# A change to a kernel

A Trainium2 kernel in raw Bass. Each change is traced through the code before it is run; then its result is given, and at the end why.

## The inputs

From the reference program:

~~~python
kernel_name = 'mk_adaln_d1_jaxref_r4_3e44fa'
_drawn_inputs = setup_inputs
def setup_inputs(seed: int=0):
    np.random.seed(seed)
    _w = jnp.asarray
    def _L0_attn_setup():
        import jax, jax.numpy as jnp
        import numpy as np
        DIM = 256
        HEADS = 16
        HEAD_DIM = DIM // HEADS
        ROPE_BASE = 500000.0
        SCALE = HEAD_DIM ** (-0.5)
        def _rope_cos_sin(T, dtype=jnp.float32):
            inv_freq = 1.0 / ROPE_BASE ** (jnp.arange(0, HEAD_DIM, 2, dtype=jnp.float32) / HEAD_DIM)
            t = jnp.arange(T, dtype=jnp.float32)
            freqs = t[:, None] * inv_freq[None, :]
            emb = jnp.concatenate([freqs, freqs], axis=-1)
            return (jnp.cos(emb).astype(dtype), jnp.sin(emb).astype(dtype))
        def _rotate_half(x):
            x1, x2 = jnp.split(x, 2, axis=-1)
            return jnp.concatenate([-x2, x1], axis=-1)
        def _apply_rope(x, cos, sin):
            return x * cos + _rotate_half(x) * sin
        key = jax.random.key(seed)
        k1, k2, k3 = jax.random.split(key, 3)
        B, T = (4, 1024)
        x = jax.random.normal(k1, (B, T, DIM), dtype=jnp.float32)
        W_qkv = jax.random.normal(k2, (DIM, 3 * DIM), dtype=jnp.float32) * DIM ** (-0.5)
        W_out = jax.random.normal(k3, (DIM, DIM), dtype=jnp.float32) * DIM ** (-0.5)
        return {'x': x, 'W_qkv': W_qkv, 'W_out': W_out}
    _L0_attn_in = _L0_attn_setup()
    def _L0_ffn_setup():
        import jax, jax.numpy as jnp
        import numpy as np
        E = 8
        K = 2
        CF = 1.25
        key = jax.random.key(seed)
        kx, kr, kg, ku, kd = jax.random.split(key, 5)
        D, F = (256, 1024)
        x = jax.random.normal(kx, (4, 512, D), dtype=jnp.float32)
        router_w = 0.02 * jax.random.normal(kr, (E, D), dtype=jnp.float32)
        wg = jax.random.normal(kg, (E, D, F), dtype=jnp.float32) / np.sqrt(D)
        wu = jax.random.normal(ku, (E, D, F), dtype=jnp.float32) / np.sqrt(D)
        wd = jax.random.normal(kd, (E, F, D), dtype=jnp.float32) / np.sqrt(F)
        return {'x': x, 'router_w': router_w, 'wg': wg, 'wu': wu, 'wd': wd}
    _L0_ffn_in = _L0_ffn_setup()
    _L0_c = _w((lambda *s: np.random.randn(*s).astype(np.float32) * 0.05)(2, 256))
    _L0_wmod = _w((lambda *s: np.random.randn(*s).astype(np.float32) * 0.05)(256, 6 * 256) * 256 ** (-0.5))
    _d = {'L0_attn_x': _L0_attn_in['x'], 'L0_attn_W_qkv': _L0_attn_in['W_qkv'], 'L0_attn_W_out': _L0_attn_in['W_out'], 'L0_ffn_router_w': _L0_ffn_in['router_w'], 'L0_ffn_wg': _L0_ffn_in['wg'], 'L0_ffn_wu': _L0_ffn_in['wu'], 'L0_ffn_wd': _L0_ffn_in['wd'], 'L0_c': _L0_c, 'L0_wmod': _L0_wmod}
    _x0 = _d['L0_attn_x']
    _d['L0_attn_x'] = jax.random.normal(jax.random.fold_in(jax.random.key(seed), 1), (2, 2048, 256), dtype=_x0.dtype)
    del _x0
    return _d
def setup_inputs(seed=0):
    import zlib
    import numpy as np
    out = dict(_drawn_inputs(seed))
    spreads = {}
    factors = {'L0_attn_W_qkv': 7.195, 'L0_attn_W_out': 6.558}
    for name, (base, spread) in spreads.items():
        noise = np.random.default_rng([zlib.crc32(name.encode()), seed]).standard_normal(out[name].shape)
        drawn = base * np.exp(spread * noise) if base else spread * noise
        out[name] = jnp.asarray(drawn.astype(out[name].dtype))
    for name, factor in factors.items():
        out[name] = (out[name] * factor).astype(out[name].dtype)
    return out
~~~

## The kernel

This version passes the check below. Parts that the changes do not touch are left out, as marked.

~~~python
from contextlib import ExitStack
import concourse.bass as bass
from concourse import mybir
P = 128
F32, F32R = mybir.dt.float32, mybir.dt.float32r
BF16, I32 = mybir.dt.bfloat16, mybir.dt.int32
ALU = mybir.AluOpType
ACT = mybir.ActivationFunctionType
AX = mybir.AxisListType.X
B, T, D = 2, 2048, 256
H, HD = 16, 16
HALF = HD // 2
N = B * T
NT = N // P
TB = NT // B
KC = D // P
HC = H // KC
E, TOPK, F = 8, 2, 1024
CAP = int(1.25 * N / E)
CT = CAP // P
XG = -(-CT // 2)
FC = F // P
HCAP = CAP // 2
WU = 5 * P + P
LAG = TB + 2
LN_EPS, DEN_EPS, TOPW_EPS, GATE_MIN = 1e-5, 1e-6, 1e-6, 0.25
TOP_BIT = 29
SEARCH = 6
NV = 5
XF = 4
FAR = 1 << 20
class Step:
    def __init__(self, k, j, rep):
        self.k, self.j, self.rep = k, j, rep
    def t(self, off):
        return self.k * 2 + (self.j + off)
    def par(self, off):
        return (self.j + off) % 2
    def half(self, off):
        return self.k + (self.j + off) // 2
def wait(eng, sem, value):
    if isinstance(value, int) and value <= 0:
        return
    assert isinstance(value, int) or bass.sinput_min_value(value) > 0
    eng.wait_ge(sem, value)
def wait_apart(eng, sem, value, apart):
    wait(eng, sem, value)
    eng.sem_inc(apart, 1)
def steps(eng, emit, segments):
    for lo, hi, looped in segments:
        if looped:
            with eng.Fori(lo // 2, hi // 2) as k:
                emit(Step(k, 0, lo))
                emit(Step(k, 1, lo + 1))
        else:
            for s in range(lo, hi):
                emit(Step(s // 2, s % 2, s))
ATT = [(-3, 4, False), (4, TB - 2, True), (TB - 2, TB + 8, False), (TB + 8, NT - 4, True),
       (NT - 4, NT + 6, False), (NT + 6, NT + TB, True), (NT + TB, NT + TB + 7, False)]
def alone(s):
    return s.rep >= NT + 6
def stages(s):
    r = s.rep
    u = r - LAG
    on = lambda t: 0 <= t < NT
    return dict(xload=on(r + 4), stats=on(r + 3), norm=on(r + 2), trh=on(r + 1), qkv=on(r), feat=on(r - 1), kv=on(r - 2),
                qload=on(u + 1), xrload=on(u), att=on(u), proj=on(u - 1), scale2=on(u - 2), second=on(u - 3),
                trh2=on(u - 4), logit=on(u - 5))
def build_program(nc, x, w_qkv, w_out, router, wg, wu, wd, c, wmod, rope, consts, out):
# ... lines 70 to 72 left out
    h2_rows = nc.dram_tensor("h2_rows", (N, D), F32, kind="Internal").ap()
    h2_t = h2_rows.rearrange("(n p) d -> n p d", p=P)
    q_store = nc.dram_tensor("q_store", (NT, P, D), F32, kind="Internal").ap()
    mod_store = nc.dram_tensor("mod_store", (B, 4, D), F32, kind="Internal").ap()
    with ExitStack() as ctx:
        def sb(name, shape, dt=F32):
            return ctx.enter_context(nc.sbuf_tensor(name, shape, dt))
        def sem(name):
            return ctx.enter_context(nc.semaphore(name))
        bank = [ctx.enter_context(nc.psum_tensor(f"bank{i}", [P, 512], F32)) for i in range(8)]
# ... lines 83 to 88 left out
        before = sb("before", [P, P], BF16)
        ones_b = sb("ones_b", [P, P], BF16)
        ones_f = sb("ones_f", [P, P])
        zeros = sb("zeros", [1, 512], BF16)
        rope_sb = sb("rope_sb", [P, TB, 3 * HALF])
        router_sb = sb("router_sb", [E, D])
        routerT = sb("routerT", [P, KC, E])
        c_sb = sb("c_sb", [B, D])
# ... lines 97 to 101 left out
        gate_sgn = sb("gate_sgn", [B, 2, D])
        mod_all = sb("mod_all", [P, B, 4, D])
        pad = sb("pad", [1, HALF])
        half_neg = sb("half_neg", [P, 1])
# ... lines 106 to 142 left out
        w_b = [sb(f"w_b{i}", [P, B, CT]) for i in range(2)]
        w_raw = sb("w_raw", [P, FC, WU])
        w_h, w_l = sb("w_h", [P, FC, WU], F32R), sb("w_l", [P, FC, WU], F32R)
        own = ExitStack()
        def sa(name, shape, dt=F32):
            return own.enter_context(nc.sbuf_tensor(name, shape, dt))
        wmod_sb = sa("wmod_sb", [P, KC, 6 * D])
        wqkv_sb = sa("wqkv_sb", [P, KC, 3 * D])
        wout_sb = sa("wout_sb", [P, KC, D])
        wout_g = [sa(f"wout_g{b}", [P, KC, D]) for b in range(B)]
        x_in = [sa(f"x_in{i}", [P, D]) for i in range(2)]
# ... lines 154 to 185 left out
        gw = sb("gw", [P, CT, D])
        xo, yo = sb("xo", [P, CT, D]), sb("yo", [P, CT, D])
        qk_ps = bank[0][:, :]
        v_ps = bank[1][:, 0:D]
        h2T_ps = bank[6][:, 0:D]
        o_ps = bank[2][:, 0:KC * (P + HC)].rearrange("p (c n) -> p c n", c=KC)
        lg_ps = [bank[6][:, D:D + E], bank[4][:, 0:E]]
        kv_ps = bank[3][:, 0:KC * (P + 1)].rearrange("p (c n) -> p c n", c=KC)
        hT_ps = bank[4][:, 0:D].rearrange("p (c n) -> p c n", c=KC)
        qT_ps = bank[5][:, 0:D]
        oT_ps = [bank[7][:, 0:D], bank[5][:, 0:D]]
        y_ps = bank[7][:, D:2 * D]
        row_ps = (bank[2][0:B, :], bank[7][0:B, :])
        ld_c, ld_mod, ld_const, ld_w = sem("ld_c"), sem("ld_mod"), sem("ld_const"), sem("ld_w")
        ld_rest, st_mod, ld_all = sem("ld_rest"), sem("st_mod"), sem("ld_all")
        ld_x, ld_q, ld_xr = ([sem(f"{n}{i}") for i in range(2)] for n in ("ld_x", "ld_q", "ld_xr"))
        st_q, st_x2, st_h2 = ([sem(f"{n}{i}") for i in range(2)] for n in ("st_q", "st_x2", "st_h2"))
        pe_pre, act_pre, dve_pre, pool_pre = sem("pe_pre"), sem("act_pre"), sem("dve_pre"), sem("pool_pre")
        link_s, plink_s = sem("link_s"), sem("plink_s")
        bn1, ag1, stat1, pow1, scale1, norm1 = (sem(n) for n in ("bn1", "ag1", "stat1", "pow1", "scale1", "norm1"))
        tr_h, hT_d, qk_done, qkv_done, neg_d = (sem(n) for n in ("tr_h", "hT_d", "qk_done", "qkv_done", "neg_d"))
        rope_m, rope_d, v_done, exp_d, feat_d = (sem(n) for n in ("rope_m", "rope_d", "v_done", "exp_d", "feat_d"))
        tr_q, qT_d, kv_d, kvb_d, kvb_link = (sem(n) for n in ("tr_q", "qT_d", "kv_d", "kvb_d", "kvb_link"))
        o_d, dmax, drec, att_d = sem("o_d"), sem("dmax"), sem("drec"), sem("att_d")
        tr_o, oT_d, y_d, x2_d = sem("tr_o"), sem("oT_d"), sem("y_d"), sem("x2_d")
        bn2, ag2, stat2, pow2, scale2 = (sem(n) for n in ("bn2", "ag2", "stat2", "pow2", "scale2"))
        norm2, pm2, h2_d = sem("norm2"), sem("pm2"), sem("h2_d")
        tr_h2, h2T_d, lg_d, lgc = sem("tr_h2"), sem("h2T_d"), sem("lg_d"), sem("lgc")
        iota_d = sem("iota_d")
# ... lines 215 to 218 left out
        facts_d, look_d, got_d, fin_l, idx_d = (sem(n) for n in ("facts_d", "look_d", "got_d", "fin_l", "idx_d"))
        raw_a, raw_b, sp_h, sp_l = sem("raw_a"), sem("raw_b"), sem("sp_h"), sem("sp_l")
        ga_d = [sem(f"ga_d{g}") for g in range(XG)]
        trx_d, xh_d, xl_d = sem("trx_d"), sem("xh_d"), sem("xl_d")
        gu_d, silu_d, hid_d, hh_d, hl_d, dn_d = (sem(n) for n in ("gu_d", "silu_d", "hid_d", "hh_d", "hl_d", "dn_d"))
        y_tile, wb_l, wb_d = sem("y_tile"), sem("wb_l"), sem("wb_d")
        gw0_d, gw_d, xo_d, ym_d, yo_d, sc_d = (sem(n) for n in ("gw0_d", "gw_d", "xo_d", "ym_d", "yo_d", "sc_d"))
        apart = sem("apart")
        block = ctx.enter_context(nc.Block())
        @block.sync
        def _(sp):
            sp.dma_start(c_sb[:, :], c).then_inc(ld_c, 16)
            sp.dma_start(const_sb[:, :], consts).then_inc(ld_c, 16)
            sp.dma_start(x_in[0][:, :], xt[0]).then_inc(ld_x[0], 16)
            sp.dma_start(x_in[1][:, :], xt[1]).then_inc(ld_x[1], 16)
            wm = wmod.rearrange("(c p) n -> p c n", p=P)
            sp.dma_start(wmod_sb[:, :, 0:2 * D], wm[:, :, 0:2 * D]).then_inc(ld_mod, 16)
            sp.dma_start(wqkv_sb[:, :, :], w_qkv.rearrange("(c p) n -> p c n", p=P)).then_inc(ld_w, 16)
            sp.dma_start(rope_sb[:, :, :], rope.rearrange("(n p) d -> p n d", p=P)).then_inc(ld_const, 16)
            sp.dma_start(wmod_sb[:, :, 2 * D:], wm[:, :, 2 * D:]).then_inc(ld_rest, 16)
            sp.dma_start(router_sb[:, :], router).then_inc(ld_rest, 16)
            sp.dma_start(wout_sb[:, :, :], w_out.rearrange("(c p) n -> p c n", p=P)).then_inc(ld_rest, 16)
            def load_weights(e, lo, done):
                hi = lo + FC // 2
                for k in range(KC):
                    for w, at in ((wg, 0), (wu, 2 * P)):
                        src = w[e, k * P:(k + 1) * P, :].rearrange("p (f n) -> p f n", n=P)
                        sp.dma_start(w_raw[:, lo:hi, at + k * P:at + (k + 1) * P], src[:, lo:hi, :]).then_inc(done, 16)
                sp.dma_start(w_raw[:, lo:hi, 4 * P:], wd[e].rearrange("(f p) n -> p f n", p=P)[:, lo:hi, :])\
                    .then_inc(done, 16)
            def step(s):
                on = stages(s)
                if on["qload"]:
                    o = 1 - LAG
                    wait(sp, o_d, s.t(o - 1))
                    wait(sp, st_q[s.par(o)], (s.half(o) + 1) * 16)
                    sp.dma_start(q_in[s.par(o)][:, :], q_store[s.t(o)]).then_inc(ld_q[s.par(o)], 16)
                if on["xrload"]:
                    o = -LAG
                    wait(sp, x2_d, s.t(o - 1))
                    sp.dma_start(x_re[s.par(o)][:, :], xt[s.t(o)]).then_inc(ld_xr[s.par(o)], 16)
                if on["second"]:
                    o = -LAG - 3
                    wait(sp, h2_d, s.t(o + 1))
                    sp.dma_start(h2_t[s.t(o)], h2[s.par(o)][:, :]).then_inc(st_h2[s.par(o)], 16)
                if on["xload"] and s.rep >= -2:
                    wait(sp, norm1, s.t(3))
                    sp.dma_start(x_in[s.par(4)][:, :], xt[s.t(4)]).then_inc(ld_x[s.par(4)], 16)
                if on["kv"]:
                    wait(sp, qT_d, s.t(-1))
                    sp.dma_start(q_store[s.t(-2)], qT[s.par(-2)][:, :]).then_inc(st_q[s.par(-2)], 16)
                if on["proj"]:
                    o = -LAG - 1
                    wait(sp, x2_d, s.t(o + 1))
                    sp.dma_start(out_t[s.t(o)], x2[s.par(o)][:, :]).then_inc(st_x2[s.par(o)], 16)
                if s.rep == 3:
                    sp.wait_ge(dve_pre, 5)
                    sp.dma_start(mod_store, mod_row[:, :, :]).then_inc(st_mod, 16)
                if s.rep == TB - 2:
                    sp.wait_ge(st_mod, 16)
                    sp.dma_start(mod_all[:, :, :, :].rearrange("p b r d -> p (b r d)"),
                                 mod_store.rearrange("b r d -> (b r d)").partition_broadcast(P)).then_inc(ld_all, 16)
                if s.rep == TB + 2:
                    load_weights(0, 0, raw_a)
                if s.rep == TB + 3:
                    load_weights(0, FC // 2, raw_b)
            steps(sp, step, ATT)
            sp.wait_ge(sp_h, 4)
            sp.wait_ge(sp_l, 4)
            load_weights(1, 0, raw_a)
            def expert(e, last):
                if last >= 1:
                    return
                wait(sp, sp_h, e * FC + FC)
                wait(sp, sp_l, e * FC + FC)
                load_weights(e + 1, FC // 2, raw_b)
                if last == 0:
                    wait(sp, sp_h, e * FC + FC + FC // 2)
                    wait(sp, sp_l, e * FC + FC + FC // 2)
                    load_weights(e + 2, 0, raw_a)
            with sp.Fori(0, (E - 2) // 2) as k:
                expert(k * 2, 0)
# ... lines 301 to 303 left out
        def _(pool):
# ... lines 305 to 326 left out
            def step(s):
                on = stages(s)
                if on["norm"]:
                    wait(pool, stat1, s.t(3))
                    wait(pool, norm1, s.t(2))
                    nc.gpsimd.tensor_tensor(rs1[:, :], ve1[s.par(2)][:, :], half_neg[:, :], ALU.pow).then_inc(pow1, 1)
                    pool.wait_ge(pow1, s.t(3))
                    nc.gpsimd.tensor_tensor(sh1[:, :], nm1[s.par(2)][:, :], rs1[:, :], ALU.mult).then_inc(scale1, 1)
                if on["scale2"]:
                    o = -LAG - 2
                    wait(pool, stat2, s.t(o + 1))
                    wait(pool, norm2, s.t(o))
                    nc.gpsimd.tensor_tensor(rs2[:, :], ve2[s.par(o)][:, :], half_neg[:, :], ALU.pow).then_inc(pow2, 1)
                    pool.wait_ge(pow2, s.t(o + 1))
                    nc.gpsimd.tensor_tensor(sh2[:, :], nm2[s.par(o)][:, :], rs2[:, :], ALU.mult).then_inc(scale2, 1)
                if on["second"]:
                    o = -LAG - 3
                    b = (s.rep + o) // TB
                    if s.rep + o == 0:
                        pool.wait_ge(ld_all, 16)
                    wait(pool, norm2, s.t(o + 1))
                    wait(pool, h2_d, s.t(o))
                    nc.gpsimd.tensor_tensor(xm2[:, :], xn2[s.par(o)][:, :], mod_all[:, b, 2, :], ALU.mult).then_inc(pm2, 1)
                    pool.wait_ge(pm2, s.t(o + 1))
                    wait(pool, st_h2[s.par(o)], s.half(o) * 16)
                    wait(pool, tr_h2, s.t(o - 1))
                    nc.gpsimd.tensor_tensor(h2[s.par(o)][:, :], xm2[:, :], mod_all[:, b, 1, :], ALU.add)\
                        .then_inc(h2_d, 1)
                if on["qkv"]:
                    wait(pool, rope_m, s.t(1))
                    wait(pool, feat_d, s.t(-1))
                    nc.gpsimd.tensor_tensor(rot[s.par(0)][:, :], rot_a[:, :], rot_b[:, :], ALU.add).then_inc(rope_d, 1)
            steps(pool, step, ATT)
            wT = lambda a: a.rearrange("p n e -> p e n")
            pool.wait_ge(r_dve, 1)
            nc.gpsimd.tensor_copy(w_hi[:, :, :], wgt[:, :, :]).then_inc(r_pool, 1)
            pool.wait_ge(r_pool, 1)
            nc.gpsimd.tensor_tensor(w_r1[:, :, :], wgt[:, :, :], w_hi[:, :, :], ALU.subtract).then_inc(r_pool, 1)
            pool.wait_ge(r_pool, 2)
            nc.gpsimd.tensor_copy(w_mid[:, :, :], w_r1[:, :, :]).then_inc(r_pool, 1)
            pool.wait_ge(r_pool, 3)
            nc.gpsimd.tensor_tensor(w_r2[:, :, :], w_r1[:, :, :], w_mid[:, :, :], ALU.subtract).then_inc(r_pool, 1)
            pool.wait_ge(r_pool, 4)
            nc.gpsimd.tensor_copy(vals[:, :, :, 2], wT(w_hi[:, :, :])).then_inc(r_pool, 1)
            nc.gpsimd.tensor_copy(vals[:, :, :, 3], wT(w_mid[:, :, :])).then_inc(r_pool, 1)
            nc.gpsimd.tensor_copy(vals[:, :, :, 4], wT(w_r2[:, :, :])).then_inc(r_pool, 1)
            def split_low(e, f, count):
                raw = raw_a if f < FC // 2 else raw_b
                wait(pool, raw, (e + 1) * 5 * 16)
                wait(pool, sp_h, count + 1)
                nc.gpsimd.tensor_tensor(w_l[:, f, :], w_raw[:, f, :], w_h[:, f, :].bitcast(F32), ALU.subtract)\
                    .then_inc(sp_l, 1)
            for f in range(FC - 2):
                split_low(0, f, f)
            def gather(rows, dst, idx, done):
                for a in range(CT):
                    nc.gpsimd.indirect_dma_start(
                        out=dst[:, a, :], out_offset=None, in_=rows,
                        in_offset=bass.IndirectOffsetOnAxis(ap=idx[:, a:a + 1], axis=0))\
                        .then_inc(done[a // 2] if isinstance(done, list) else done, 16)
            for i in range(2):
                pool.wait_ge(st_h2[i], NT // 2 * 16)
                pool.wait_ge(st_x2[i], NT // 2 * 16)
# ... lines 390 to 415 left out
        def _(act):
# ... lines 417 to 420 left out
            def step(s):
                on = stages(s)
                if on["trh"]:
                    b = (s.rep + 1) // TB
                    if s.rep == -1:
                        act.wait_ge(dve_pre, 3)
                    wait(act, tr_h, s.t(2))
                    wait(act, qkv_done, s.t(0))
                    for k in range(KC):
                        ins = nc.scalar.activation(hT[s.par(1)][:, k, :], hT_ps[:, k, :], ACT.Identity,
                                                   bias=mod_col[:, 0, k, b:b + 1], scale=mod_col[:, 1, k, b:b + 1])
                    ins.then_inc(hT_d, 1)
                if on["norm"]:
                    wait(act, scale1, s.t(3))
                    wait(act, tr_h, s.t(2))
                    nc.scalar.activation(hn[:, :], x_in[s.par(2)][:, :], ACT.Identity, bias=sh1[:, :],
                                         scale=rs1[:, :]).then_inc(norm1, 1)
                if on["feat"]:
                    wait(act, rope_d, s.t(0))
                    wait(act, feat_d, s.t(-1))
                    nc.scalar.activation(neg[:, :], rot[s.par(-1)][:, :], ACT.Relu, scale=-1.0).then_inc(neg_d, 1)
                if on["feat"]:
                    wait(act, neg_d, s.t(0))
                    nc.scalar.activation(ex[:, :], neg[:, :], ACT.Exp, scale=-1.0).then_inc(exp_d, 1)
                if on["proj"]:
                    o = -LAG - 1
                    wait(act, tr_o, s.t(o + 1))
                    wait(act, y_d, s.t(o))
                    nc.scalar.copy(attT[:, :], oT_ps[alone(s)]).then_inc(oT_d, 1)
                if on["qkv"]:
                    wait(act, qkv_done, s.t(1))
                    wait(act, kv_d, s.t(-1))
                    if s.rep < 2:
                        act.wait_ge(plink_s, 7)
                    nc.scalar.copy(vx[s.par(0)][:, :, 0:P], v_ps.rearrange("p (c n) -> p c n", c=KC)).then_inc(v_done, 1)
                if on["kv"]:
                    wait(act, tr_q, s.t(-1))
                    wait(act, st_q[s.par(-2)], s.half(-2) * 16)
                    nc.scalar.copy(qT[s.par(-2)][:, :], qT_ps).then_inc(qT_d, 1)
                if on["logit"]:
                    o = -LAG - 5
                    wait(act, lg_d, s.t(o + 1))
                    nc.scalar.copy(logits[:, s.t(o), :], lg_ps[alone(s)]).then_inc(lgc, 1)
                if on["scale2"]:
                    o = -LAG - 2
                    wait(act, scale2, s.t(o + 1))
                    wait(act, pm2, s.t(o - 1))
                    nc.scalar.activation(xn2[s.par(o)][:, :], x2[s.par(o)][:, :], ACT.Identity, bias=sh2[:, :], scale=rs2[:, :])\
                        .then_inc(norm2, 1)
                if on["trh2"]:
                    o = -LAG - 4
                    wait(act, tr_h2, s.t(o + 1))
                    wait(act, lg_d, s.t(o))
                    nc.scalar.copy(h2T[:, :], h2T_ps).then_inc(h2T_d, 1)
            steps(act, step, ATT)
            act.wait_ge(r_act, 1)
            nc.scalar.activation(big[1][:, :, :], big[0][:, :, :], ACT.Exp).then_inc(act_pre, 1)
            def split_high(e, f, count, implied=False):
                raw = raw_a if f < FC // 2 else raw_b
                wait(act, raw, (e + 1) * 5 * 16)
                if not implied:
                    wait(act, dn_d, count - FC + 1)
                nc.scalar.copy(w_h[:, f, :], w_raw[:, f, :]).then_inc(sp_h, 1)
            for f in range(FC - 2):
                split_high(0, f, f)
            def x_high(e, par, g, bk=7):
                n = min(2, CT - 2 * g) * P
                wait(act, trx_d, e * XG + g + 1)
                nc.scalar.copy(xT_h[par][:, :, 2 * g * P:2 * g * P + n],
                               bank[bk][:, 0:2 * n].rearrange("p (c n) -> p c n", c=KC)).then_inc(xh_d, 1)
            for g in range(XG):
                x_high(0, 0, g, bk=g)
            def expert(e, par, last):
                def gate_weight(a):
                    wait(act, wb_d, e + 1)
                    if a:
                        wait(act, gw_d, e * CT + a)
                    nc.scalar.activation(gw0[:, :], mod_all[:, 0, 3, :], ACT.Copy, scale=w_b[par][:, 0, a:a + 1])\
                        .then_inc(gw0_d, 1)
                for f in range(FC):
# ... lines 501 to 524 left out
        def _(dve):
            chain = [0]
            def link(ins):
                chain[0] += 1
                ins.then_inc(link_s, 1)
                dve.wait_ge(link_s, chain[0])
            V = nc.vector
# ... lines 532 to 538 left out
            def mod_rows():
                dve.wait_ge(pe_pre, 3)
                V.tensor_copy(routerT[:, :, :], bank[6][:, 0:KC * E].rearrange("p (c e) -> p c e", c=KC))
                V.tensor_copy(mod_row[:, 1, :], row_ps[0][:, D:])
                V.tensor_scalar(mod_row[:, 2, :], row_ps[1][:, 0:D], 1.0, None, ALU.add)
                for i, g in enumerate((row_ps[0][:, 0:D], row_ps[1][:, D:])):
                    V.tensor_scalar(gate_sgn[:, i, :], g, 0.0, 2.0, ALU.is_ge, ALU.mult)
                    link(V.tensor_scalar(gate_mag[:, i, :], g, -1.0, None, ALU.mult))
                    link(V.tensor_tensor(gate_mag[:, i, :], g, gate_mag[:, i, :], ALU.max))
                link(V.tensor_scalar(gate_mag[:, :, :], gate_mag[:, :, :], GATE_MIN, None, ALU.max))
                V.scalar_tensor_tensor(mod_row[:, 0:4:3, :], gate_sgn[:, :, :], -1.0, gate_mag[:, :, :],
                                       ALU.add, ALU.mult).then_inc(dve_pre, 1)
                V.tensor_copy(same_e[:, :], same_f)
            def gate_wout(b):
                dve.wait_ge(ld_all, 16)
                V.tensor_tensor(wout_g[b][:, :, :], wout_sb[:, :, :],
                                mod_all[:, b, 0, :].unsqueeze(1).to_broadcast([P, KC, D]), ALU.mult).then_inc(dve_pre, 1)
            def stats(src, st, mv, nm, ve, bn, ag, done, count):
                V.bn_stats(st[:, :], src).then_inc(bn, 1)
                wait_apart(dve, bn, count, apart)
                V.bn_aggr(mv[:, :], st[:, :]).then_inc(ag, 1)
                dve.wait_ge(ag, count)
                V.tensor_scalar(nm[:, :], mv[:, 0:1], -1.0, None, ALU.mult)
                V.tensor_scalar(ve[:, :], mv[:, 1:2], LN_EPS, None, ALU.add).then_inc(done, 1)
            def step(s):
                on = stages(s)
                if s.rep == -1:
                    dve.wait_ge(ld_w, 16)
                    V.tensor_scalar(wqkv_sb[:, :, 0:D], wqkv_sb[:, :, 0:D], float(HD) ** -0.5, None, ALU.mult)\
                        .then_inc(dve_pre, 1)
                if on["stats"]:
                    wait(dve, ld_x[s.par(3)], (s.half(3) + 1) * 16)
                    wait(dve, scale1, s.t(2))
                    stats(x_in[s.par(3)][:, :], st1, mv1, nm1[s.par(3)], ve1[s.par(3)], bn1, ag1, stat1, s.t(4))
                if s.rep in (TB, TB + 1):
                    gate_wout(s.rep - TB)
                if on["qkv"]:
                    if s.rep == 0:
                        dve.wait_ge(ld_const, 16)
                    cs = rope_sb[:, s.t(-(s.rep // TB) * TB), :]
                    wait(dve, qk_done, s.t(1))
                    wait(dve, rope_d, s.t(0))
                    g = 2 * D // HALF
                    V.tensor_tensor(rot_a[:, :].rearrange("p (g d) -> p g d", d=HALF),
                                    qk_ps.rearrange("p (g d) -> p g d", d=HALF),
                                    cs[:, 0:HALF].unsqueeze(1).to_broadcast([P, g, HALF]), ALU.mult)
                    qv = qk_ps.rearrange("p (g a d) -> p g a d", a=2, d=HALF)
                    rv = rot_b[:, :].rearrange("p (g a d) -> p g a d", a=2, d=HALF)
                    V.tensor_tensor(rv[:, :, 0, :], qv[:, :, 1, :],
                                    cs[:, 2 * HALF:].unsqueeze(1).to_broadcast([P, g // 2, HALF]), ALU.mult)
# ... lines 589 to 596 left out
                if on["att"]:
                    o = -LAG
                    wait(dve, o_d, s.t(o + 1))
                    V.tensor_scalar(den_m[:, :, :], o_ps[:, :, P:], DEN_EPS, None, ALU.max).then_inc(dmax, 1)
# ... lines 601 to 604 left out
                    V.tensor_tensor(att[:, :].rearrange("p (c h d) -> p c h d", c=KC, d=HD),
                                    o_ps[:, :, 0:P].rearrange("p c (h d) -> p c h d", d=HD),
                                    den_r[:, :, :].unsqueeze(3).to_broadcast([P, KC, HC, HD]), ALU.mult)\
                        .then_inc(att_d, 1)
                if on["proj"]:
                    o = -LAG - 1
                    wait(dve, y_d, s.t(o + 1))
                    wait(dve, ld_xr[s.par(o)], (s.half(o) + 1) * 16)
                    wait(dve, st_x2[s.par(o)], s.half(o) * 16)
                    wait(dve, norm2, s.t(o - 1))
                    V.tensor_tensor(x2[s.par(o)][:, :], y_ps, x_re[s.par(o)][:, :], ALU.add).then_inc(x2_d, 1)
                    dve.wait_ge(x2_d, s.t(o + 1))
                    wait(dve, scale2, s.t(o - 1))
                    stats(x2[s.par(o)][:, :], st2, mv2, nm2[s.par(o)], ve2[s.par(o)], bn2, ag2, stat2, s.t(o + 1))
                if s.rep == 2:
                    mod_rows()
                if s.rep in (TB + 1, NT + 1):
                    b = s.rep // TB - 1
                    dve.wait_ge(kv_d, s.rep - 1)
                    V.tensor_tensor(kvb[b][:, :, 0:P], kv_ps[:, :, 0:P],
                                    blk[:, 0:P].unsqueeze(1).to_broadcast([P, KC, P]), ALU.mult)
                    V.tensor_tensor(kvb[b][:, :, P:], kv_ps[:, :, P:P + 1].to_broadcast([P, KC, HC]),
                                    blk[:, P:].unsqueeze(1).to_broadcast([P, KC, HC]), ALU.mult).then_inc(kvb_d, 1)
            steps(dve, step, ATT)
            b8 = lambda a: a.unsqueeze(2).to_broadcast([P, NT, E])
            rev_b = rev[:, :].unsqueeze(1).to_broadcast([P, NT, E])
            X = [t[:, :, :] for t in big]
            Y = [t[:, :] for t in small]
            TT, RED = V.tensor_tensor, V.tensor_reduce
            for i in range(TOP_BIT + 2):
                V.memset(bits[:, i, :], 1 << (TOP_BIT - i) if i <= TOP_BIT else 0)
            dve.wait_ge(lgc, NT)
            dve.wait_ge(plink_s, 13)
# ... lines 638 to 715 left out
            def describe_tiles(e):
                sl = slot[:, e, :]
                TT(tile_ge[:, :, :], sl.unsqueeze(2).to_broadcast([P, NT, CT + 1]),
                   tile_thr[:, :].unsqueeze(1).to_broadcast([P, NT, CT + 1]), ALU.is_ge).then_inc(ge_d, 1)
                dve.wait_ge(ge_d, e + 1)
                RED(tile_no[:, :], tile_ge[:, :, 1:], AX, ALU.add).then_inc(tn_d, 1)
                TT(in_tile[:, :, :], tile_ge[:, :, 0:CT], tile_ge[:, :, 1:], ALU.subtract).then_inc(in_d, 1)
                dve.wait_ge(tn_d, e + 1)
                V.scalar_tensor_tensor(row_in[:, :], tile_no[:, :], -float(P), sl, ALU.mult, ALU.add).then_inc(ri_d, 1)
            def describe_facts(e, part):
                sl = slice(part * NT // 2, (part + 1) * NT // 2)
                if part == 0:
                    wait(dve, look_d, e)
                    dve.wait_ge(in_d, e + 1)
                TT(facts[:, sl, :, :], vals[:, e, sl, :].unsqueeze(3).to_broadcast([P, NT // 2, NV, CT]),
                   in_tile[:, sl, :].unsqueeze(2).to_broadcast([P, NT // 2, NV, CT]), ALU.mult)
            def describe_rows(e, part):
                if part == 0:
                    dve.wait_ge(ri_d, e + 1)
                sl = slice(part * P // 4, (part + 1) * P // 4)
                TT(onehot[:, sl, :], iota_b[:, sl, :], row_in[:, :].unsqueeze(1).to_broadcast([P, P // 4, NT]),
                   ALU.is_equal).then_inc(facts_d, 1)
            def describe(e):
                describe_tiles(e)
                for part in range(2):
                    describe_facts(e, part)
                for part in range(4):
                    describe_rows(e, part)
            def chained(sem, base):
                n = [0]
                def lk(ins):
                    n[0] += 1
                    ins.then_inc(sem, 1)
                    dve.wait_ge(sem, base + n[0])
                return lk
# ... lines 751 to 763 left out
            def find_weights(e, par):
                lk = chained(wb_l, e * 3)
                lk(TT(w_slot[:, 0, :], got[:, 2, :], got[:, 3, :], ALU.add))
                V.tensor_scalar(w_slot[:, 2, :], got[:, 1, :], float(TB) + 0.5, None, ALU.is_ge)
                lk(TT(w_slot[:, 1, :], w_slot[:, 0, :], got[:, 4, :], ALU.add))
                lk(TT(w_b[par][:, 1, :], w_slot[:, 2, :], w_slot[:, 1, :], ALU.mult))
                TT(w_b[par][:, 0, :], w_slot[:, 1, :], w_b[par][:, 1, :], ALU.subtract).then_inc(wb_d, 1)
# ... lines 771 to 775 left out
            def x_low(e, par, g, bk=7):
                n = min(2, CT - 2 * g) * P
                wait(dve, xh_d, e * XG + g + 1)
                sl = slice(2 * g * P, 2 * g * P + n)
                V.tensor_tensor(xT_l[par][:, :, sl], bank[bk][:, 0:2 * n].rearrange("p (c n) -> p c n", c=KC),
                                xT_h[par][:, :, sl].bitcast(F32), ALU.subtract).then_inc(xl_d, 1)
            for g in range(XG):
                x_low(0, 0, g, bk=g)
            def weigh(e):
                wait(dve, sc_d, e * CT * 16 + 16)
                for a in range(CT):
                    if a == CT - 1:
                        wait(dve, dn_d, (e + 1) * FC)
                    elif a % 2 == 0:
                        wait(dve, y_tile, e * (CT // 2) + a // 2 + 1)
                    V.tensor_tensor(yo[:, a, :], bank[4 + a // 2][:, a % 2 * D:(a % 2 + 1) * D], gw[:, a, :], ALU.mult)\
                        .then_inc(ym_d, 1)
            def combine(e, lo, hi):
                wait(dve, xo_d, (e + 1) * CT * 16)
                for a in range(lo, hi):
                    wait(dve, ym_d, e * CT + a + 2)
                    V.tensor_tensor(yo[:, a, :], yo[:, a, :], xo[:, a, :], ALU.add).then_inc(yo_d, 1)
            def expert(e, par, first=False, last=False, ahead=True):
                if not first:
                    weigh(e - 1)
                for f in range(FC):
# ... lines 802 to 816 left out
                    if f < CT:
                        wait(dve, gw0_d, e * CT + f + 1)
                        V.scalar_tensor_tensor(gw[:, f, :], mod_all[:, 1, 3, :], w_b[par][:, 1, f:f + 1], gw0[:, :],
                                               ALU.mult, ALU.add).then_inc(gw_d, 1)
                    if f == 1 and not last:
# ... lines 822 to 842 left out
        def _(pe):
            MM = nc.tensor.matmul
            TR = nc.tensor.transpose
            pe.wait_ge(act_pre, 1)
            for k in range(KC):
                last = TR(bank[0][:, k * B:(k + 1) * B], c_act[:, k * P:(k + 1) * P], ident[0:B, 0:B])
            last.then_inc(pe_pre, 1)
            pe.wait_ge(dve_pre, 1)
            pe.wait_ge(ld_mod, 16)
            for i in range(2):
                for m in range(KC):
                    for k in range(KC):
                        at = i * D + m * P
                        last = MM(bank[1][:, (i * KC + m) * B:(i * KC + m + 1) * B], wmod_sb[:, k, at:at + P],
                                  cT[:, k, :], start=k == 0, stop=k == KC - 1)
            last.then_inc(pe_pre, 1)
            def mod_rows():
                pe.wait_ge(ld_rest, 48)
                for i in range(2):
                    for k in range(KC):
                        at = 2 * D + i * 2 * D
                        MM(row_ps[i], cT[:, k, :], wmod_sb[:, k, at:at + 2 * D], start=k == 0, stop=k == KC - 1)
                for k in range(KC):
                    last = TR(bank[6][:, k * E:(k + 1) * E], router_sb[:, k * P:(k + 1) * P], ident[0:E, 0:E])
                last.then_inc(pe_pre, 1)
            def step(s):
                on = stages(s)
                if on["trh"]:
                    wait(pe, norm1, s.t(2))
                    wait(pe, hT_d, s.t(1))
                    for k in range(KC):
                        last = TR(hT_ps[:, k, :], hn[:, k * P:(k + 1) * P], ident[:, :])
# ... lines 875 to 887 left out
                if on["kv"]:
                    wait(pe, feat_d, s.t(-1))
                    wait(pe, qT_d, s.t(-2))
                    for k in range(KC):
                        last = TR(qT_ps[:, k * P:(k + 1) * P], feat[:, k * P:(k + 1) * P], ident[:, :])
                    last.then_inc(tr_q, 1)
                    wait(pe, v_done, s.t(-1))
                    if (s.rep - 2) % TB == 0:
                        if s.rep == 2:
                            pe.wait_ge(plink_s, 4)
                        else:
                            pe.wait_ge(kvb_d, 1)
                        MM(bank[3][:, :], zeros[0:1, 0:P], zeros[0:1, :], start=True, stop=False, skip_group_check=True)
                    for k in range(KC):
                        last = MM(kv_ps[:, k, :], feat[:, D + k * P:D + (k + 1) * P], vx[s.par(-2)][:, k, :],
                                  start=False, stop=False, skip_group_check=True)
                    last.then_inc(kv_d, 1)
                if s.rep == 1:
                    mod_rows()
                if on["proj"]:
                    o = -LAG - 1
                    wait(pe, att_d, s.t(o + 1))
                    if alone(s):
                        wait(pe, oT_d, s.t(o))
                    else:
                        wait(pe, x2_d, s.t(o))
                    for k in range(KC):
                        last = TR(oT_ps[alone(s)][:, k * P:(k + 1) * P], att[:, k * P:(k + 1) * P], ident[:, :])
                    last.then_inc(tr_o, 1)
                if on["att"]:
                    o = -LAG
                    b = (s.rep + o) // TB
                    if s.rep == LAG:
                        pe.wait_ge(dve_pre, 5)
                    if s.rep in (LAG, NT + 2):
                        pe.wait_ge(kvb_d, b + 1)
                    wait(pe, ld_q[s.par(o)], (s.half(o) + 1) * 16)
# ... lines 925 to 929 left out
                if on["logit"]:
                    o = -LAG - 5
                    wait(pe, h2T_d, s.t(o + 1))
                    if alone(s):
# ... lines 934 to 937 left out
                if on["proj"]:
                    o = -LAG - 1
                    b = (s.rep + o) // TB
                    wait(pe, oT_d, s.t(o + 1))
                    if s.rep == LAG + 1:
                        pe.wait_ge(dve_pre, 7)
                    if alone(s):
# ... lines 945 to 948 left out
                if on["trh2"]:
                    o = -LAG - 4
                    if s.rep + o == 0:
                        pe.wait_ge(dve_pre, 5)
                    wait(pe, h2_d, s.t(o + 1))
                    wait(pe, h2T_d, s.t(o))
                    if on["logit"] and s.rep <= NT + 6:
                        wait(pe, lgc, s.t(o if not alone(s) else o - 1))
                    for k in range(KC):
                        last = TR(h2T_ps[:, k * P:(k + 1) * P], h2[s.par(o)][:, k * P:(k + 1) * P], ident[:, :])
# ... lines 959 to 975 left out
            def look(e):
                wait(pe, facts_d, e * 4 + 4)
                for n in range(NT):
                    last = MM(bank[7][:, 0:NV * CT], onehot[:, :, n], facts[:, n, :, :].rearrange("p v a -> p (v a)"),
                              start=n == 0, stop=n == NT - 1)
                last.then_inc(look_d, 1)
            def transpose_x(e, g, first=False):
                tiles = range(2 * g, min(2 * g + 2, CT))
                wait(pe, ga_d[g], (e + 1) * len(tiles) * 16)
                if not first:
                    wait(pe, xl_d, e * XG + g)
                    wait(pe, got_d, e + 1)
                for k in range(KC):
                    for j, a in enumerate(tiles):
                        at = (k * len(tiles) + j) * P
                        last = TR(bank[g if first else 7][:, at:at + P], xg[:, a, k * P:(k + 1) * P], ident[:, :])
                last.then_inc(trx_d, 1)
            PASSES = ((0, 0), (0, 1), (1, 0))
# ... lines 994 to 998 left out
            def expert(e, par, last_e):
                W, XT = (w_h, w_l), (xT_h[par], xT_l[par])
                def gate_up(f):
# ... lines 1002 to 1004 left out
                    for h in range(2):
# ... lines 1006 to 1008 left out
                        for m in range(2):
                            n = 0
                            for k in range(KC):
                                for i, j in PASSES:
                                    at = (2 * m + k) * P
                                    last = MM(bank[2 * h + m][:, 0:HCAP], W[i][:, f, at:at + P], XT[j][:, k, cols],
                                              start=n == 0, stop=n == 3 * KC - 1)
                                    n += 1
# ... lines 1017 to 1046 left out
def kernel(L0_attn_x, L0_attn_W_qkv, L0_attn_W_out, L0_ffn_router_w, L0_ffn_wg, L0_ffn_wu, L0_ffn_wd, L0_c, L0_wmod):
# ... lines 1048 to 1053 left out
    rope = np.concatenate([np.cos(ang), np.sin(ang), -np.sin(ang)], axis=1).astype(np.float32)
    row = np.arange(P)
    consts = np.concatenate([
        row[:, None] == row[None, :],
        row[:, None] // HD == row[None, :] // HD,
        row[:, None] // HD == np.arange(HC)[None, :],
        row[:, None] == np.arange(E)[None, :],
        row[:, None] % E == row[None, :] % E,
    ], axis=1).astype(np.float32)
    arrays = {
        "x": L0_attn_x, "w_qkv": L0_attn_W_qkv, "w_out": L0_attn_W_out, "router": L0_ffn_router_w, "wg": L0_ffn_wg,
        "wu": L0_ffn_wu, "wd": L0_ffn_wd, "c": L0_c, "wmod": L0_wmod, "rope": rope, "consts": consts,
    }
    arrays = {n: np.ascontiguousarray(a) for n, a in arrays.items()}
    aps = {n: nc.dram_tensor(n, a.shape, mybir.dt.from_np(a.dtype), kind="ExternalInput").ap()
           for n, a in arrays.items()}
    out = nc.dram_tensor("out", (B, T, D), F32, kind="ExternalOutput").ap()
# ... lines 1071 to 1074 left out
~~~

## The check

Each version is built for the chip and then run in the instruction-level simulator with its race detector on. The run must end, and the outputs must be finite and agree with the reference within bounds. A version can fail by a data race, a semaphore race, a deadlock, NaN or inf, wrong values, a read of memory that it has not written, or a refusal by the build. The simulator fills memory that was never written with NaN and refuses most reads of bytes that still belong to an earlier tile.

## Change 1, to the kernel above

~~~diff
--- before.py
+++ after.py
@@ -21,6 +21,7 @@
 XG = -(-CT // 2)
 FC = F // P
 HCAP = CAP // 2
+WEIGHT_LOADS = 2 * KC + 1
 WU = 5 * P + P
 LAG = TB + 2
 LN_EPS, DEN_EPS, TOPW_EPS, GATE_MIN = 1e-5, 1e-6, 1e-6, 0.25
@@ -235,17 +236,17 @@
             sp.dma_start(wmod_sb[:, :, 0:2 * D], wm[:, :, 0:2 * D]).then_inc(ld_mod, 16)
             sp.dma_start(wqkv_sb[:, :, :], w_qkv.rearrange("(c p) n -> p c n", p=P)).then_inc(ld_w, 16)
             sp.dma_start(rope_sb[:, :, :], rope.rearrange("(n p) d -> p n d", p=P)).then_inc(ld_const, 16)
-            sp.dma_start(wmod_sb[:, :, 2 * D:], wm[:, :, 2 * D:]).then_inc(ld_rest, 16)
-            sp.dma_start(router_sb[:, :], router).then_inc(ld_rest, 16)
-            sp.dma_start(wout_sb[:, :, :], w_out.rearrange("(c p) n -> p c n", p=P)).then_inc(ld_rest, 16)
-            def load_weights(e, lo, done):
+            def load_weights(e, lo, done, parts=range(WEIGHT_LOADS)):
                 hi = lo + FC // 2
-                for k in range(KC):
-                    for w, at in ((wg, 0), (wu, 2 * P)):
-                        src = w[e, k * P:(k + 1) * P, :].rearrange("p (f n) -> p f n", n=P)
-                        sp.dma_start(w_raw[:, lo:hi, at + k * P:at + (k + 1) * P], src[:, lo:hi, :]).then_inc(done, 16)
-                sp.dma_start(w_raw[:, lo:hi, 4 * P:], wd[e].rearrange("(f p) n -> p f n", p=P)[:, lo:hi, :])\
-                    .then_inc(done, 16)
+                for part in parts:
+                    if part < 2 * KC:
+                        w, at, k = (wg, wu)[part // KC], (0, 2 * P)[part // KC], part % KC
+                        src = w[e, k * P:(k + 1) * P, :].rearrange("p (f n) -> p f n", n=P)[:, lo:hi, :]
+                        dst = w_raw[:, lo:hi, at + k * P:at + (k + 1) * P]
+                    else:
+                        src = wd[e].rearrange("(f p) n -> p f n", p=P)[:, lo:hi, :]
+                        dst = w_raw[:, lo:hi, 4 * P:]
+                    sp.dma_start(dst, src).then_inc(done, 16)
             def step(s):
                 on = stages(s)
                 if on["qload"]:
@@ -271,17 +272,26 @@
                     o = -LAG - 1
                     wait(sp, x2_d, s.t(o + 1))
                     sp.dma_start(out_t[s.t(o)], x2[s.par(o)][:, :]).then_inc(st_x2[s.par(o)], 16)
-                if s.rep == 3:
+                if s.rep in (-1, 0):
+                    at = (s.rep + 1) * 2 * D + 2 * D
+                    sp.dma_start(wmod_sb[:, :, at:at + 2 * D], wm[:, :, at:at + 2 * D]).then_inc(ld_rest, 16)
+                if s.rep == 1:
+                    sp.dma_start(router_sb[:, :], router).then_inc(ld_rest, 16)
+                    sp.dma_start(wout_sb[:, :, :], w_out.rearrange("(c p) n -> p c n", p=P)).then_inc(ld_rest, 16)
+                if s.rep == TB - 2:
                     sp.wait_ge(dve_pre, 5)
                     sp.dma_start(mod_store, mod_row[:, :, :]).then_inc(st_mod, 16)
-                if s.rep == TB - 2:
-                    sp.wait_ge(st_mod, 16)
-                    sp.dma_start(mod_all[:, :, :, :].rearrange("p b r d -> p (b r d)"),
-                                 mod_store.rearrange("b r d -> (b r d)").partition_broadcast(P)).then_inc(ld_all, 16)
-                if s.rep == TB + 2:
-                    load_weights(0, 0, raw_a)
-                if s.rep == TB + 3:
-                    load_weights(0, FC // 2, raw_b)
+                if 0 <= s.rep - (TB - 1) < 4:
+                    row = s.rep - (TB - 1)
+                    if row == 0:
+                        sp.wait_ge(st_mod, 16)
+                    for b in range(B):
+                        sp.dma_start(mod_all[:, b, row, :], mod_store[b, row, :].partition_broadcast(P))\
+                            .then_inc(ld_all, 16)
+                if 0 <= s.rep - (LAG + 1) < WEIGHT_LOADS:
+                    part = s.rep - (LAG + 1)
+                    load_weights(0, 0, raw_a, parts=(part,))
+                    load_weights(0, FC // 2, raw_b, parts=(part,))
             steps(sp, step, ATT)
             sp.wait_ge(sp_h, 4)
             sp.wait_ge(sp_l, 4)
@@ -343,7 +353,7 @@
                     o = -LAG - 3
                     b = (s.rep + o) // TB
                     if s.rep + o == 0:
-                        pool.wait_ge(ld_all, 16)
+                        pool.wait_ge(ld_all, 4 * B * 16)
                     wait(pool, norm2, s.t(o + 1))
                     wait(pool, h2_d, s.t(o))
                     nc.gpsimd.tensor_tensor(xm2[:, :], xn2[s.par(o)][:, :], mod_all[:, b, 2, :], ALU.mult).then_inc(pm2, 1)
@@ -372,7 +382,7 @@
             nc.gpsimd.tensor_copy(vals[:, :, :, 4], wT(w_r2[:, :, :])).then_inc(r_pool, 1)
             def split_low(e, f, count):
                 raw = raw_a if f < FC // 2 else raw_b
-                wait(pool, raw, (e + 1) * 5 * 16)
+                wait(pool, raw, (e + 1) * WEIGHT_LOADS * 16)
                 wait(pool, sp_h, count + 1)
                 nc.gpsimd.tensor_tensor(w_l[:, f, :], w_raw[:, f, :], w_h[:, f, :].bitcast(F32), ALU.subtract)\
                     .then_inc(sp_l, 1)
@@ -477,7 +487,7 @@
             nc.scalar.activation(big[1][:, :, :], big[0][:, :, :], ACT.Exp).then_inc(act_pre, 1)
             def split_high(e, f, count, implied=False):
                 raw = raw_a if f < FC // 2 else raw_b
-                wait(act, raw, (e + 1) * 5 * 16)
+                wait(act, raw, (e + 1) * WEIGHT_LOADS * 16)
                 if not implied:
                     wait(act, dn_d, count - FC + 1)
                 nc.scalar.copy(w_h[:, f, :], w_raw[:, f, :]).then_inc(sp_h, 1)
@@ -550,7 +560,7 @@
                                        ALU.add, ALU.mult).then_inc(dve_pre, 1)
                 V.tensor_copy(same_e[:, :], same_f)
             def gate_wout(b):
-                dve.wait_ge(ld_all, 16)
+                dve.wait_ge(ld_all, 2 * B * 16)
                 V.tensor_tensor(wout_g[b][:, :, :], wout_sb[:, :, :],
                                 mod_all[:, b, 0, :].unsqueeze(1).to_broadcast([P, KC, D]), ALU.mult).then_inc(dve_pre, 1)
             def stats(src, st, mv, nm, ve, bn, ag, done, count):
@@ -570,8 +580,8 @@
                     wait(dve, ld_x[s.par(3)], (s.half(3) + 1) * 16)
                     wait(dve, scale1, s.t(2))
                     stats(x_in[s.par(3)][:, :], st1, mv1, nm1[s.par(3)], ve1[s.par(3)], bn1, ag1, stat1, s.t(4))
-                if s.rep in (TB, TB + 1):
-                    gate_wout(s.rep - TB)
+                if s.rep in (TB + 1, TB + 2):
+                    gate_wout(s.rep - TB - 1)
                 if on["qkv"]:
                     if s.rep == 0:
                         dve.wait_ge(ld_const, 16)
@@ -616,7 +626,7 @@
                     dve.wait_ge(x2_d, s.t(o + 1))
                     wait(dve, scale2, s.t(o - 1))
                     stats(x2[s.par(o)][:, :], st2, mv2, nm2[s.par(o)], ve2[s.par(o)], bn2, ag2, stat2, s.t(o + 1))
-                if s.rep == 2:
+                if s.rep == 3:
                     mod_rows()
                 if s.rep in (TB + 1, NT + 1):
                     b = s.rep // TB - 1
@@ -857,7 +867,7 @@
                                   cT[:, k, :], start=k == 0, stop=k == KC - 1)
             last.then_inc(pe_pre, 1)
             def mod_rows():
-                pe.wait_ge(ld_rest, 48)
+                pe.wait_ge(ld_rest, 64)
                 for i in range(2):
                     for k in range(KC):
                         at = 2 * D + i * 2 * D
@@ -902,7 +912,7 @@
                         last = MM(kv_ps[:, k, :], feat[:, D + k * P:D + (k + 1) * P], vx[s.par(-2)][:, k, :],
                                   start=False, stop=False, skip_group_check=True)
                     last.then_inc(kv_d, 1)
-                if s.rep == 1:
+                if s.rep == 3:
                     mod_rows()
                 if on["proj"]:
                     o = -LAG - 1
~~~

### Trace

1. The hunks, in order.
 - `WEIGHT_LOADS = 2 * KC + 1` is a new constant, 5.
 - The three `ld_rest` loads leave the sync preamble. `load_weights` gains `parts` and writes the same `w_raw` slices.
 - In the sync `step`: `wmod_sb` halves load at reps -1 and 0, and router and `wout_sb` at rep 1. The `mod_store` write moves from rep 3 to TB-2. `mod_all` loads row by row at reps TB-1..TB+2, two DMAs per rep on `ld_all`. Weights load one part per rep from LAG+1.
 - The pool's `ld_all` wait becomes `4 * B * 16`.
 - The `raw` waits use `WEIGHT_LOADS`.
 - `gate_wout` waits `ld_all` at `2 * B * 16` and moves to reps TB+1 and TB+2.
 - DVE `mod_rows` moves from rep 2 to 3. PE `mod_rows` moves from rep 1 to 3 and waits `ld_rest` at 64.

2. Numbers: TB = 16, NT = 32, LAG = 18, KC = 2, FC = 8, B = 2. `ATT` unrolls -3..3, 14..23, 28..37 and 48..54. It loops 4..13, 24..27 and 38..47, where `rep` takes only the values 4, 5, 24, 25, 38 and 39. The new conditions use reps -1, 0, 1, 3, 14, 15..18 and 19..23, all unrolled. Each block is therefore emitted exactly once.

3. `load_weights`: parts 0 and 1 are `wg` with k = 0, 1 at columns 0 and P. Parts 2 and 3 are `wu` at 2P and 3P. Part 4 is `wd` at 4P. These are the old destinations in another order. Reps 19..23 give parts 0..4 to each half, so `raw_a` and `raw_b` each reach 80. The waits need `(0 + 1) * 5 * 16` = 80, which is every expert-0 increment. The next `raw_a` load follows `sp.wait_ge(sp_h, 4)`, and `split_high` raises `sp_h` only after its own wait on `raw`. That count cannot be filled by a later load.

4. `ld_rest`: rep -1 loads columns 512..1023, rep 0 loads 1024..1535, and rep 1 loads router and `wout_sb`. That is four DMAs, 64 in total, and `pe.wait_ge(ld_rest, 64)` needs all of them. The preamble matmuls read `wmod_sb` columns below 512, which the late loads do not touch. `gate_wout` reads `wout_sb` after the DVE passed `pe_pre` 3, which follows the PE's wait on 64.

5. Could PE `mod_rows` at rep 3 close a cycle? Sync must reach rep 1, where its `xload` wait is `norm1` >= 4. ACT makes that in its rep 1 from `tr_h` >= 3, which PE issues in rep 1. DVE waits `pe_pre` 3 at the end of its rep 3. The printed PE waits before `mod_rows` at rep 3 are `feat_d` >= 2, `qT_d` >= 1 and `v_done` >= 2, and these concern tiles 0 and 1. No cycle appears in the printed lines. The rest of PE's `qkv` part is left out.

6. Banks for `mod_rows`: it writes banks 2, 6 and 7. `o_ps` in bank 2 first belongs to `att`, at rep 18, after PE's `dve_pre` 5 wait. Bank 7 starts with `proj` at rep 19, and bank 6 with `trh2` at rep 22. The DVE has read all three banks before the fifth `dve_pre`, so this place closes. The move from rep 2 to 3 passes no other printed `dve_pre` increment; lines 532 to 538 are left out.

7. `mod_store`: rep 14 waits `dve_pre` 5 and writes. Rep 15 waits `st_mod` 16 before the first read, and the later rows sit behind it on the same issuing queue. `mod_store[b, row, :].partition_broadcast(P)` matches `mod_all[:, b, row, :]`, 128 by 256. The order store-then-load holds.

8. `ld_all` now has eight DMAs:
 - rep 15: row 0, both batches (total 32)
 - rep 16: row 1 (64)
 - rep 17: row 2 (96)
 - rep 18: row 3 (128)

 The pool waits for 128, which is every increment. The DVE waits for 64, which is half of them. Can the row 2 increments reach the semaphore while that DVE wait is pending?

9. The DVE waits at rep 17, after that rep's `stats`. Sync issues row 2 at its own rep 17. Its waits there are these:
 - `qload` has o = -17. `o_d` at t(-18) is -1, so it is skipped, and `st_q[0]` at 16 concerns tile 0.
 - `xload` waits `norm1` >= 20, for tile 19. That tile's `stat1` comes from DVE rep 16.
 - `kv` waits `qT_d` >= 16, for tile 15. ACT copies it after `tr_q` 16, and PE transposes it after `feat_d` >= 16. Tile 15's `feat` belongs to rep 16 by `feat=on(r - 1)`.
 - `xrload`, `second` and `proj` are off at u = -1.

 None of these needs the DVE to have passed the `ld_all` wait of its rep 17. Sync may issue row 2 while the DVE still waits, and no wait on `ld_all` stands between the issues of rows 1 and 2.

10. Does queue order rescue the count? The Trainium skill's page on DMA (Bandwidth & Descriptors) states that completion is not FIFO per issuing engine. It adds that engines finish independently, each posting +1, and that two DMAs in flight on one semaphore can fill each other's counts. With row 2 in flight up to 96 increments can arrive, so 64 can be reached while some of row 0 or row 1 has not landed. The reader is `mod_all[:, b, 0, :]` in `gate_wout(0)`, which needs row 0.

11. Does waiting for 64 instead of 32 give enough margin? With only rows 0 and 1 issued, 64 means both rows landed. With row 2 added, some of the 64 may belong to row 2, so 64 no longer means both rows landed. Row 3 could add more, though at sync rep 18 its `qT_d` >= 17 leads to tile 16's `feat`, after the DVE wait if the left-out lines place `feat` in DVE rep 17. Row 2 alone is enough. The old code had a single DMA on `ld_all`, and its wait of 16 was exact.

12. Later uses: `gate_wout(1)` meets the same 64 at rep 18. PE's `dve_pre` 7 at rep 19 follows both calls. The pool's wait for 128 at rep 21 comes before the later reads of rows 1 and 2.

13. Weighing: the reordered loads, banks, weight counts and total waits close. The wait `dve.wait_ge(ld_all, 2 * B * 16)` does not, because increments from the row 2 DMAs are unordered with it and can meet it. In actual timing row 0 has probably landed, so wrong values are less likely than a report from the race detector. The forecast is a semaphore race on `ld_all`.

Verdict before the run: it fails with a semaphore race (chance of passing: 10 in 100).

### Result

The version failed with a semaphore race.

~~~text
SemaphoreRace: SP (I-147) increments semaphore 106:ld_all from 64 to 80 and is not ordered after DVE (I-3332)'s wait for it >= 64, which can be met by SP (I-139) (incremented it to 48), SP (I-140) (incremented it to 64) and also by SP (I-140) (incremented it to 64) and this update: on hardware the wait may pass after either.
~~~

## Trying a fix

Steps 8 to 11 found this. SP I-139 and I-140 are row 1's two `ld_all` DMAs, reaching 48 and 64. I-147 is row 2's first, raising 64 to 80 beside DVE I-3332's wait for 64. Row 0, the only row `gate_wout` reads, needs its own count.

~~~diff
--- before.py
+++ after.py
@@ -200,4 +200,5 @@
         ld_c, ld_mod, ld_const, ld_w = sem("ld_c"), sem("ld_mod"), sem("ld_const"), sem("ld_w")
         ld_rest, st_mod, ld_all = sem("ld_rest"), sem("st_mod"), sem("ld_all")
+        ld_gate = sem("ld_gate")
         ld_x, ld_q, ld_xr = ([sem(f"{n}{i}") for i in range(2)] for n in ("ld_x", "ld_q", "ld_xr"))
         st_q, st_x2, st_h2 = ([sem(f"{n}{i}") for i in range(2)] for n in ("st_q", "st_x2", "st_h2"))
@@ -288,5 +289,5 @@
                     for b in range(B):
                         sp.dma_start(mod_all[:, b, row, :], mod_store[b, row, :].partition_broadcast(P))\
-                            .then_inc(ld_all, 16)
+                            .then_inc(ld_all if row else ld_gate, 16)
                 if 0 <= s.rep - (LAG + 1) < WEIGHT_LOADS:
                     part = s.rep - (LAG + 1)
@@ -354,5 +355,5 @@
                     b = (s.rep + o) // TB
                     if s.rep + o == 0:
-                        pool.wait_ge(ld_all, 4 * B * 16)
+                        pool.wait_ge(ld_all, 3 * B * 16)
                     wait(pool, norm2, s.t(o + 1))
                     wait(pool, h2_d, s.t(o))
@@ -561,5 +562,5 @@
                 V.tensor_copy(same_e[:, :], same_f)
             def gate_wout(b):
-                dve.wait_ge(ld_all, 2 * B * 16)
+                dve.wait_ge(ld_gate, B * 16)
                 V.tensor_tensor(wout_g[b][:, :, :], wout_sb[:, :, :],
                                 mod_all[:, b, 0, :].unsqueeze(1).to_broadcast([P, KC, D]), ALU.mult).then_inc(dve_pre, 1)
~~~

Row 0's two DMAs alone raise the new semaphore to 32, and the DVE waits for all 32. Rows 1 to 3 raise `ld_all` to 96, which is the pool's whole wait. Neither wait can borrow a later increment. The patch needs one more semaphore, and the printed declarations leave room for it. A left-out wait on `ld_all`, or a fault elsewhere in the change that this one hid, is the remaining risk. Chance of passing: 86 in 100.

The patched version passed the check.

The run confirms that no race is left on either wait; the patched version was not run on a chip. It cures the fault: the DVE counts both row 0 DMAs, the pool all six others, and no sync issue is held back. It costs one semaphore. A wait in sync for `dve_pre` 6 before row 2 would also order the increments, but would tie that load to the DVE's progress.

## Why change 1 failed

With equal DMA increments such as these, a wait for at least a count is safe from an increment it did not count only if that increment is ordered after the wait, or after the increments the wait counted. Row 2's increments had neither order, by the waits listed in step 9 and the completion rule of step 10.

On hardware the wait could pass while part of row 1, which `gate_wout` does not read, is late. That is not run.

The trace in hindsight. Steps 8 to 11 decided it, and the message answers the question that closes step 8.

Step 5 is false where it says "The printed PE waits before `mod_rows` at rep 3 are `feat_d` >= 2, `qT_d` >= 1 and `v_done` >= 2". The printed `trh` block also waits, for `norm1` >= 5 and `hT_d` >= 4. Those concern tiles 4 and 3, made in ACT's rep 2, so they add no cycle.

Steps 5 and 6 lean on left-out lines and say so. Step 11's remark on row 3 rests on where the left-out lines place `feat`; the outcome does not need it. The patched version passed, so the rest of the change hid no second fault that the check reports.

To carry over. When one DMA is split into several on one semaphore, compare each wait with all increments that can be issued before the waiting engine passes it; a consumer that needs only the first pieces can have its own semaphore, or wait for all the pieces where that closes no cycle, or have a wait hold back the later issues until the first pieces have landed or the consumer's wait has passed.
